# A change to a kernel

A Trainium2 kernel in raw Bass. Each change is traced through the code before it is run; then its result is given, and at the end why.

## The inputs

From the reference program:

~~~python
kernel_name = 'mk_adaln_ffn_d2_seqx_r8_b57a33'
~~~

The reference program's inputs, by name, type and shape:

~~~text
x: float32 [128, 32, 512]
cond_128: float32 [128, 128]
fside_S_0: float32 [32]
L0_cond_weight: float32 [32, 8, 9]
L0_cond_c_weight: float32 [32, 128]
L0_ffn_W_gate: float32 [512, 8]
L0_ffn_b_gate: float32 [8]
L0_ffn_W_e: float32 [8, 512, 512]
L0_ffn_b_e: float32 [8, 512]
L1_cond_W0: float32 [128, 128]
L1_cond_b0: float32 [128]
L1_cond_W1: float32 [128, 128]
L1_cond_b1: float32 [128]
L1_cond_W2: float32 [128, 8]
L1_cond_b2: float32 [8]
L1_cond_weight: float32 [8, 32, 32, 1]
L1_cond_bias_k: float32 [8, 32]
L1_ffn_qweight: int32 [64, 512]
L1_ffn_scales: float32 [512, 1]
L1_ffn_zeros: float32 [512, 1]
L1_ffn_bias: float32 [512]
~~~

## The kernel

This version passes the check below. Parts that the changes do not touch are left out, as marked.

~~~python
from contextlib import ExitStack
import numpy as np
import concourse.bass as bass
from concourse import mybir
F32 = mybir.dt.float32
BF16 = mybir.dt.bfloat16
F32R = mybir.dt.float32r
I32 = mybir.dt.int32
U32 = mybir.dt.uint32
ALU = mybir.AluOpType
ACT = mybir.ActivationFunctionType
AX = mybir.AxisListType
P = 128
N, C, L = 128, 32, 512
SUB = P // C
NG = N // SUB
TAPS, PAD, CG = 9, 4, 8
PH = L // P
B = 32
MH = P // B
SHIFTS = 3
KW = TAPS + 2 * (PH - 1)
E = 8
REGION = P + N * C
NT = (2 * N * C - E) // P + E
SURE = 2 * N * C // P
U = 4
XR = 4
FR = 8
DEPTH = 3
DR = 8
LK = L + 2
NO_PAIR = 1 << 20
EARLY = 8
AHEAD = 4
PRIMED = 4
BLOCKS = N * C // P
PARTS = 4
RS = B + 2
RK = 2 * B + 6
def live(i, n):
    return not isinstance(i, int) or 0 <= i < n
def wait(eng, sem, value):
    if not isinstance(value, int) or value > 0:
        eng.wait_ge(sem, value)
def stepped(eng, step, first, lo, hi, last):
    assert (hi - lo) % U == 0 and lo % U == 0
    for i in range(first, lo):
        step(i, i % U)
    with eng.Fori(0, (hi - lo) // U) as k:
        base = k * U + lo
        for j in range(U):
            step(base + j, j)
    for i in range(hi, last):
        step(i, i % U)
def unrolled(step, first, last):
    for i in range(first, last):
        step(i, i % U)
def ring_count(i, j, ring):
    return (i - j % ring) * (16 // ring) + 16
def build_program(nc, x, cond, fside, conv_w, ctx_w, w_gate, b_gate, w_e, b_e,
                  w0, b0, w1, b1, w2, b2, mix_w, mix_b, qweight, scales, zeros, bias, out):
    ctx = ExitStack()
    with ctx:
        def sb(name, shape, dt=F32):
            return ctx.enter_context(nc.sbuf_tensor(name, shape, dt))
        def sem(name):
            return ctx.enter_context(nc.semaphore(name))
        def dram(name, shape):
            return nc.dram_tensor(name, shape, F32, kind="Internal").ap()
# ... lines 71 to 76 left out
        out_g = out.rearrange("(g s) c l -> g (s c) l", s=SUB)
# ... lines 78 to 81 left out
        token_rows = rows_r[0:RK, :]
        mix_bd = sb("mix_bd", [P, NG, P])
        wq = sb("wq", [P, 4, L], F32R)
        scale_bc = sb("scale_bc", [P, L])
# ... lines 86 to 97 left out
        orow_list = sb("orow_list", [P, 2, LK])
        orow = orow_list[:, :, 0:L]
        ident = sb("ident", [P, P])
        before = sb("before", [P, P], BF16)
# ... lines 102 to 179 left out
        words = sb("words", [P, PH, L], I32)
        wsel = words[0:C, 1:4, :].bitcast(F32).rearrange("o a (b q i) -> o (a b) q i", q=PH, i=C)
        wfull = words[0:C, 0, 0:C * KW].bitcast(F32).rearrange("o (i k) -> o i k", k=KW)
        gate_bias = words[:, 3, 0:NG * E].bitcast(F32).rearrange("p (g e) -> p g e", e=E)
        nib_shift = sb("nib_shift", [P, 1], I32)
        block_i = orow_list[:, 1, 0:BLOCKS * E].rearrange("p (j e) -> p j e", e=E)
        least_n = phases[:, 0, :, :].rearrange("p s l -> p (s l)")[:, 0:BLOCKS * E].rearrange("p (j e) -> p j e", e=E)
        pairs_first = words[:, :, :].bitcast(F32).rearrange("p (a k) n -> p a k n", k=2)
        y_t = we[:, 0:2, :, :].rearrange("p e q n -> p (e q) n")
        found = we[:, 2:6, :, :].rearrange("p e q n -> p (e q) n").rearrange("p (g k) n -> p g k n", k=2)
        high = sb("high", [P, 2, L], F32R)
        low = sb("low", [P, 2, L], F32R)
        zero_row = sb("zero_row", [P, RK])
        ones_r = sb("ones_r", [P, RK], F32R)
        cls_i = sb("cls_i", [P, 1], I32)
        cls_p = sb("cls_p", [P, 1])
        term = sb("term", [P, 4])
        ysum = sb("ysum", [P, FR])
        terms_w = sb("terms_w", [RK, L], F32R)
        lane_i = sb("lane_i", [P, 1], I32)
        odd_i = sb("odd_i", [P, 1], I32)
        odd = sb("odd", [P, 1])
        even = sb("even", [P, 1])
        bank = [ctx.enter_context(nc.psum_tensor(f"bank{i}", [P, 512], F32)) for i in range(4)]
        ps_both = ctx.enter_context(nc.psum_tensor("bank45", [P, 2, 512], F32))
        bank += [ps_both[:, 0, :], ps_both[:, 1, :]]
        bank += [ctx.enter_context(nc.psum_tensor(f"bank{i}", [P, 512], F32)) for i in (6, 7)]
        ps_conv, ps_rank, ps_misc = bank[2:4], bank[6], bank[7]
        ps_exp = bank[2:4]
        ps_w = bank[4:7]
        ps_kernels = bank[0:2]
        gate_out = ps_both[:, :, :].rearrange("t b (q n) -> t (b q) n", q=2)
        ps_mix, ps_lin, ps_terms, ps_low = bank[4:6], bank[0:4], bank[6:8], bank[0:2]
        ident_ready = sem("ident_ready")
        pads_ready = sem("pads_ready")
        consts = sem("consts")
        others_one = sem("others_one")
        mixbd_zero = sem("mixbd_zero")
        mixb_one = sem("mixb_one")
        mixb_split = sem("mixb_split")
        wfull_zero = sem("wfull_zero")
        convw_in = sem("convw_in")
        cond_in = sem("cond_in")
        fs_in = sem("fs_in")
        gate_in = sem("gate_in")
        gate_ident = sem("gate_ident")
        partial_ready = sem("partial_ready")
        bg_in = sem("bg_in")
        mlp_in = sem("mlp_in")
        q_in = sem("q_in")
        be_in = sem("be_in")
        we_in = sem("we_in")
        x_in = [sem(f"x_in{i}") for i in range(XR)]
        dve_taps = sem("dve_taps")
        act_taps = sem("act_taps")
        wT_done = sem("wT_done")
        wconv_ready = sem("wconv_ready")
        condT_done = sem("condT_done")
        condT_ready = sem("condT_ready")
        ctx_mm = sem("ctx_mm")
        gate_sum = sem("gate_sum")
        ctx_ready = sem("ctx_ready")
        gbias_ready = sem("gbias_ready")
        deq = sem("deq")
        act_split = sem("act_split")
        dve_split = sem("dve_split")
        conv_done = sem("conv_done")
# ... lines 247 to 261 left out
        table = sem("table")
        early = sem("early")
        tab_done = sem("tab_done")
        tab_ready = sem("tab_ready")
        head_out = sem("head_out")
        mlp_mm = sem("mlp_mm")
        mlp_ev = sem("mlp_ev")
        mix_out = sem("mix_out")
        mix_in = sem("mix_in")
        list_in = [sem(f"list_in{i}") for i in range(U)]
        lT_ready = sem("lT_ready")
        exp_done = sem("exp_done")
        sum_ready = sem("sum_ready")
        result_ready = sem("result_ready")
        result_out = [sem(f"result_out{i}") for i in range(U)]
        key_ready = sem("key_ready")
        pair_ready = sem("pair_ready")
        scatter2_go = sem("scatter2_go")
        pairs_in = [sem(f"pairs_in{i}") for i in range(FR)]
        first_in = [sem(f"first_in{i}") for i in range(PRIMED)]
        x3_in = [sem(f"x3_in{i}") for i in range(XR)]
        ya_ready = sem("ya_ready")
        y_ready = sem("y_ready")
        mixed_done = sem("mixed_done")
        terms_done = sem("terms_done")
        high_ready = sem("high_ready")
        thigh_ready = sem("thigh_ready")
        low_ready = sem("low_ready")
        tlow_ready = sem("tlow_ready")
        lin_done = sem("lin_done")
        biased_done = sem("biased_done")
        colsum_done = sem("colsum_done")
        scaled_ready = sem("scaled_ready")
        out_ready = sem("out_ready")
        out_out = [sem(f"out_out{i}") for i in range(2)]
        N_CONSTS = 18
        WARM_START = 8
        N_RANK = 10
        N_NIBBLES = N_RANK + 3 + 2 + 4 * 2
        N_DEQ = N_NIBBLES + 3 + 3 + 3
        zeros_t = orow_list[:, 0, :]
        lo1, hi1 = U, NG // 2
        mlp_first = NG - 10
        snap = hi1
        counted = snap - 1
        N_EARLY = 19
        lo2, hi2 = 2 * U, NT // U * U - 2 * U
        block = ctx.enter_context(nc.Block())
        def filled_by(g):
            return EARLY + E * (g + 2)
        def y_of(g):
            return htok[:, g, :] if g < PRIMED else y_t[:, g % FR, :]
        def pick_taps(copy, phases_of, taps_ready):
            for t in range(SHIFTS):
                for p in phases_of:
                    k0 = PH * t - p + PH - 1
                    ins = copy(wsel[:, t * PH + p, :, :], wfull[:, :, k0:k0 + PH].rearrange("o i q -> o q i"))
                ins.then_inc(taps_ready, 1)
        def list_of(a, ja):
            return first_list[a] if isinstance(a, int) and a < len(first_list) else xt[:, ja, :]
        def split_phase(copy, q, jq, jb, samples=slice(0, SUB)):
            return copy(phases[q * C:(q + 1) * C, jb, samples, 1:P + 1],
                        x_quad[jq].rearrange("c s (l q) -> c q s l", q=PH)[:, q, samples, :])
        for_dve, for_act = slice(0, SUB // 2), slice(SUB // 2, SUB)
        @block.sync
        def _(sp):
            sp.dma_start(x_quad[0], x_sub[0]).then_inc(x_in[0], 16)
            sp.wait_ge(wfull_zero, 1)
            for s in range(2):
                rows = slice(s * CG, (s + 1) * CG)
                sp.dma_start(wfull[rows, rows, PH - 1:PH - 1 + TAPS], conv_w[rows]).then_inc(convw_in, 16)
            sp.dma_start(cond_sb[:, :], cond).then_inc(cond_in, 16)
# ... lines 334 to 338 left out
            def load_we(e):
                return sp.dma_start(we[:, bass.ds(e, 1), :, :].rearrange("m a p n -> m (a p n)"),
                                    w_e[bass.ds(e, 1)].rearrange("a (m p) n -> m (a p n)", p=PH)).then_inc(we_in, 16)
            def zero_head(e):
                return sp.dma_start(lists_d[bass.ds(e * REGION, P), :], zeros_t).then_inc(head_out, 16)
# ... lines 344 to 353 left out
            sp.wait_ge(early, N_EARLY)
            for j, s in enumerate(scattered):
                sp.wait_ge(s, 32 * len(range(j, counted, U)))
            row_reg = sp.alloc_register("row_reg")
            def list_step(s, j):
                a = s + U
                if live(a, NT):
                    ja = j
                    if isinstance(a, int) and a == EARLY:
                        sp.wait_ge(head_out, 16 * E)
                        for i, scat in enumerate(scattered):
                            sp.wait_ge(scat, 32 * len(range(i, NG, U)))
                        sp.wait_ge(tab_ready, 2)
                    if isinstance(a, int) and a < EARLY:
                        sp.reg_load(row_reg, tab_early[0:1, 0, a:a + 1])
                    else:
                        sp.reg_load(row_reg, tab[0:1, bass.ds(a - EARLY, 1)])
                    row = sp.snap(row_reg, min_val=0, max_val=E * REGION - P)
                    if isinstance(a, int) and a == XR:
                        sp.wait_ge(act_split, NG)
                        sp.wait_ge(dve_split, NG)
                    if not isinstance(a, int) or a >= XR:
                        wait(sp, lT_ready, a - XR + 1)
                        wait(sp, pair_ready, a - XR + 1)
                    for mh in range(MH):
                        sp.dma_start(list_of(a, ja)[mh * B:(mh + 1) * B, :].rearrange("r (h n) -> r h n", h=MH),
                                     lists_d[bass.ds(row, P), mh * P:(mh + 1) * P].rearrange("(h r) n -> r h n", r=B)
                                     ).then_inc(list_in[ja], 16)
                    sp.dma_start(keys[:, ja, :], lists_d[bass.ds(row, P), L:LK]).then_inc(list_in[ja], 16)
            for s in range(-U, 20):
                list_step(s, s % U)
                if s >= 16:
                    g = s - 16
                    sp.dma_start(htok[:, g, :], x_g[g]).then_inc(x3_in[g % XR], 16)
            stepped(sp, list_step, 20, 20, hi2 - U, NT - U)
            def load_x(a):
                sp.dma_start(xt[:, a % XR, :], x_g[a]).then_inc(x3_in[a % XR], 16)
            def load_pairs(a):
                sp.dma_start(found[:, a % FR, :, :], pairs_g[a]).then_inc(pairs_in[a % FR], 16)
            sp.wait_ge(exp_done, NT)
            for g in range(PRIMED, PRIMED + DEPTH):
                for i, done in enumerate(result_out):
                    sp.wait_ge(done, 16 * len(range(i, min(filled_by(g), NT), U)))
                load_pairs(g)
                sp.wait_ge(lT_ready, len(range(NT)) - (NT - 1 - g) % XR)
                load_x(g)
            def row_step(g, j):
                sp.wait_ge(out_ready, g + 1)
                sp.dma_start(out_g[g], orow[:, j % 2, :]).then_inc(out_out[j % 2], 16)
                a = g + PRIMED + DEPTH
                if a < NG:
                    wait(sp, ya_ready, a - XR + 1)
                    load_x(a)
                    wait(sp, y_ready, a - FR + 1)
                    load_pairs(a)
            unrolled(row_step, 0, NG)
            for s in out_out:
                sp.wait_ge(s, 16 * (NG // 2))
        @block.gpsimd
        def _(pool):
            pool.memset(ident[:, :], 0.0).then_inc(ident_ready, 1)
            pool.wait_ge(ident_ready, 1)
            pool.affine_select(out=ident[:, :], in_=ident[:, :], compare_op=ALU.not_equal, fill=1.0, base=0,
                               pattern=[[-1, P]], channel_multiplier=1).then_inc(ident_ready, 1)
            pool.wait_ge(ident_ready, 2)
            for edge in (0, P + 1):
                pool.memset(phases[:, :, :, edge:edge + 1], 0.0).then_inc(pads_ready, 1)
            for p in range(PH):
                pool.tensor_copy(wg[:, p, E:], ident[:, :]).then_inc(gate_ident, 1)
            pool.memset(before[:, :], 1.0).then_inc(consts, 1)
            pool.wait_ge(consts, 1)
            pool.dma_start(wg[:, :, 0:E], w_gate.rearrange("(m p) e -> m p e", p=PH)).then_inc(gate_in, 16)
            pool.affine_select(out=before[:, :], in_=before[:, :], compare_op=ALU.is_ge, fill=0.0, base=-1,
                               pattern=[[1, P]], channel_multiplier=-1).then_inc(consts, 1)
            pool.memset(ones[:, :], 1.0).then_inc(consts, 1)
            pool.memset(others[:, :], 1.0).then_inc(others_one, 1)
            pool.wait_ge(others_one, 1)
            pool.affine_select(out=others[:, :], in_=others[:, :], compare_op=ALU.is_ge, fill=0.0, base=0,
                               pattern=[[-1, P]], channel_multiplier=1).then_inc(consts, 1)
            exact = dict(allow_small_or_imprecise_dtypes=True)
            pool.iota(iota_e[:, :], pattern=[[1, E]], base=0, channel_multiplier=0, **exact).then_inc(consts, 1)
            pool.iota(region[:, :], pattern=[[REGION, E]], base=P, channel_multiplier=0, **exact).then_inc(consts, 1)
            pool.iota(rank_init[:, 0:E], pattern=[[REGION, E]], base=P, channel_multiplier=0, **exact).then_inc(consts, 1)
            pool.memset(rank_init[:, E:], 0.0).then_inc(consts, 1)
            pool.iota(lane[:, :], pattern=[[0, 1]], base=0, channel_multiplier=1, **exact).then_inc(consts, 1)
            pool.iota(lane_i[:, :], pattern=[[0, 1]], base=0, channel_multiplier=1).then_inc(consts, 1)
            pool.memset(zero_row[:, :], 0.0).then_inc(consts, 1)
            pool.memset(prefix[:, :, :], 0.0).then_inc(consts, 1)
            pool.iota(slot_e[:, :, :], pattern=[[1, EARLY], [0, E]], base=0, channel_multiplier=0, **exact).then_inc(consts, 1)
            pool.memset(one_row[:, :], 1.0).then_inc(consts, 1)
            pool.iota(block_i, pattern=[[1, BLOCKS], [0, E]], base=1, channel_multiplier=0, **exact).then_inc(consts, 1)
# ... lines 445 to 454 left out
            def scatter_step(g, j):
                wait(pool, tok_ready, g + 1)
                wait(pool, key_ready, g + 1)
                wait(pool, rowi_ready, g + 1)
                pool.sem_inc(scatter_go, 1)
                for k in range(2):
                    pool.indirect_dma_start(lists_d, bass.IndirectOffsetOnAxis(ap=row_i[:, j, k:k + 1], axis=0),
                                            token_list[:, j, :], None, bounds_check=E * REGION - 1,
                                            oob_is_err=False).then_inc(scattered[j], 16)
            stepped(pool, scatter_step, 0, lo1, hi1, NG)
            for s in range(NT):
                if s < PARTS:
                    pool.memset(token_rows[:, s * N * C // PARTS:(s + 1) * N * C // PARTS].bitcast(F32), 1.0).then_inc(mixb_one, 1)
                elif s < 2 * PARTS:
                    groups = slice((s - PARTS) * NG // PARTS, (s - PARTS + 1) * NG // PARTS)
                    pool.memset(mix_bd[:, groups, :], 0.0).then_inc(mixbd_zero, 1)
                pool.wait_ge(result_ready, s + 1)
                pool.wait_ge(pair_ready, s + 1)
                if s == EARLY:
                    for i, done in enumerate(result_out):
                        pool.wait_ge(done, 16 * len(range(i, EARLY, U)))
                pool.sem_inc(scatter2_go, 1)
# ... lines 477 to 479 left out
                for g in range(PRIMED):
                    if s == filled_by(g) + 2:
                        pool.wait_ge(deq, N_DEQ)
                        for i, done in enumerate(result_out):
                            pool.wait_ge(done, 16 * len(range(i, filled_by(g), U)))
                        wait(pool, y_ready, g - 1)
                        pool.dma_start(pairs_first[:, g % 2, :, :], pairs_g[g]).then_inc(first_in[g], 16)
            for a in range(PRIMED, NG):
                pool.wait_ge(x3_in[a % XR], ring_count(a, a % U, XR))
                pool.wait_ge(pairs_in[a % FR], (a - PRIMED) // FR * 16 + 16)
                pool.wait_ge(y_ready, a)
                wait(pool, out_ready, a - FR + 1)
                pool.tensor_tensor(y_of(a), xt[:, a % XR, :], found[:, a % FR, 0, :], ALU.add).then_inc(ya_ready, 1)
        @block.scalar
        def _(act):
            act.wait_ge(wfull_zero, 1)
            for s in range(2, C // CG):
                rows = slice(s * CG, (s + 1) * CG)
                act.dma_start(wfull[rows, rows, PH - 1:PH - 1 + TAPS], conv_w[rows]).then_inc(convw_in, 16)
            act.dma_start(bg_bc[:, :], b_gate.rearrange("(a e) -> a e", a=1).to_broadcast((P, E))).then_inc(bg_in, 16)
# ... lines 500 to 552 left out
            def step2(s, j):
                a = s
                if live(a, NT):
                    wait(act, sum_ready, a + 1)
                    wait(act, result_out[j], (a - j) * (16 // U))
                    act.activation(ring_b[:, j, :], ring_a[:, j % 2, :], ACT.Relu, scale=0.5).then_inc(result_ready, 1)
            def store_mix():
                act.wait_ge(mlp_ev, 11)
                act.wait_ge(mixb_split, 3)
                act.dma_start(mixb_d[0], mixb_hi[:, :].bitcast(F32)).then_inc(mix_out, 16)
                act.dma_start(mixb_d[1], mixb_lo[:, :].bitcast(F32)).then_inc(mix_out, 16)
                act.dma_start(mix_d, mix_sb[:, :, :]).then_inc(mix_out, 16)
            def load_mix_bias():
                act.wait_ge(mix_out, 48)
                act.wait_ge(mixb_one, PARTS)
                for half in range(2):
                    pair = 2 * B + 2 * half
                    act.dma_start(token_rows[pair:pair + 2, :].bitcast(F32),
                                  mixb_d[half:half + 1].rearrange("a n c -> a (n c)").to_broadcast((2, N * C))).then_inc(mix_in, 16)
            def load_mix(s):
                act.wait_ge(mixbd_zero, PARTS)
                rows = slice(s * C, (s + 1) * C)
                act.dma_start(mix_bd[rows, :, rows],
                              mix_d.rearrange("(g s) i o -> s i g o", s=SUB)[s]).then_inc(mix_in, 16)
            for s in range(lo2):
                step2(s, s % U)
                act.dma_start(words[s:P:8, :, :], qweight.rearrange("(q w) n -> w q n", q=PH)).then_inc(q_in, 16)
                if s == 1:
                    act.dma_start(scale_bc[:, :], scales.rearrange("n a -> a n").to_broadcast((P, L))).then_inc(q_in, 16)
                if s == 3:
                    act.dma_start(zero_bc[:, :], zeros.rearrange("n a -> a n").to_broadcast((P, L))).then_inc(q_in, 16)
# ... lines 584 to 593 left out
            def high_sums(g):
                wait(act, terms_done, g + 1)
                act.copy(token_rows[0:RS, g * P:(g + 1) * P], ps_terms[g % 2][0:RS, 0:P]).then_inc(thigh_ready, 1)
            def high_part(a):
                wait(act, mixed_done, a + 1)
                wait(act, lin_done, a - 1)
                act.copy(high[:, a % 2, :], ps_mix[a % 2][:, :]).then_inc(high_ready, 1)
            stepped(act, step2, 28, 28, hi2, hi2)
            for s in range(hi2, NT):
# ... lines 603 to 619 left out
        def _(dve):
            def split_x(a, ja):
                wait(dve, x_in[ja], ring_count(a, ja, XR))
                wait(dve, conv_done, a - 1)
                split_phase(dve.tensor_copy, 0, ja, ja % 2)
                split_phase(dve.tensor_copy, 1, ja, ja % 2)
            def split_third(ja):
                split_phase(dve.tensor_copy, 2, ja, ja % 2, for_dve).then_inc(dve_split, 1)
# ... lines 628 to 639 left out
            def deq_step(ins):
                deqs[0] += 1
                ins.then_inc(deq, 1)
                dve.wait_ge(deq, deqs[0])
            def odd_even():
                deq_step(dve.tensor_scalar(odd_i[:, :], lane_i[:, :], 1, None, ALU.bitwise_and))
                deq_step(dve.tensor_copy(odd[:, :], odd_i[:, :]))
                deq_step(dve.tensor_scalar(even[:, :], odd[:, :], -1.0, 1.0, ALU.mult, ALU.add))
            def nibble_shifts():
                dve.wait_ge(q_in, 16 * (8 + 3))
                deq_step(dve.tensor_scalar(nib_shift[:, :], lane_i[:, :], 7, None, ALU.bitwise_and))
                deq_step(dve.tensor_scalar(nib_shift[:, :], nib_shift[:, :], 2, None, ALU.logical_shift_left))
            def nibbles(first):
                nibble = orow[:, 1, :].bitcast(I32)
                for q in (first, first + 1):
                    deq_step(dve.tensor_scalar(nibble, words[:, q, :], nib_shift[:, 0:1], 15, ALU.logical_shift_right, ALU.bitwise_and))
                    deq_step(dve.tensor_copy(wq[:, q, :], nibble))
            def rank_masks():
                deq_step(dve.tensor_scalar(ones_r[:, :], zero_row[:, :], 1.0, None, ALU.add))
                deq_step(dve.tensor_scalar(cls_i[:, :], lane_i[:, :], 1, None, ALU.logical_shift_right))
                deq_step(dve.tensor_copy(cls_p[:, :], cls_i[:, :]))
                deq_step(dve.tensor_scalar(term[:, 3:4], cls_p[:, :], 0.0, -1.0, ALU.is_equal, ALU.mult))
                deq_step(dve.tensor_scalar(term[:, 0:1], cls_p[:, :], float(B // 2), -1.0, ALU.is_equal, ALU.mult))
                deq_step(dve.tensor_tensor(term[:, 0:1], term[:, 0:1], term[:, 3:4], ALU.add))
                deq_step(dve.tensor_scalar(term[:, 1:2], cls_p[:, :], float(B), None, ALU.is_equal))
                deq_step(dve.tensor_scalar(term[:, 3:4], cls_p[:, :], float(B + 1), None, ALU.is_equal))
                deq_step(dve.tensor_tensor(term[:, 1:2], term[:, 1:2], term[:, 3:4], ALU.add))
                deq_step(dve.tensor_scalar(term[:, 2:3], cls_p[:, :], float(B + 2), None, ALU.is_equal))
# ... lines 668 to 670 left out
            def rank_sums():
                dve.wait_ge(colsum_done, 1)
                deq_step(dve.tensor_tensor(full, ps_low[0][0:RK, :], scale_bc[0:RK, :], ALU.mult))
                deq_step(dve.scalar_tensor_tensor(full, zero_bc[0:RK, :], float(-L), full, ALU.mult, ALU.add))
                deq_step(dve.tensor_scalar(full, full, term[0:RK, 1:2], None, ALU.mult))
            def rank_rows():
                deq_step(dve.scalar_tensor_tensor(full, zero_bc[0:RK, :], term[0:RK, 0:1], full, ALU.mult, ALU.add))
                deq_step(dve.scalar_tensor_tensor(full, bias_bc[0:RK, :], term[0:RK, 2:3], full, ALU.mult, ALU.add))
                deq_step(dve.tensor_copy(full_high.bitcast(F32R), full))
            def rank_split():
                deq_step(dve.tensor_tensor(full_low, full, full_high, ALU.subtract))
                deq_step(dve.tensor_scalar(full, full_high, even[0:RK, 0:1], None, ALU.mult))
                deq_step(dve.scalar_tensor_tensor(terms_w[:, :], full_low, odd[0:RK, 0:1], full, ALU.mult, ALU.add))
# ... lines 684 to 686 left out
            def context_columns():
# ... lines 688 to 695 left out
                dve.tensor_tensor(gate_bias[:, :, :], ctx_col[:, :].rearrange("p (g a) -> p g a", a=1).to_broadcast((P, NG, E)),
                                  bank[0][:, 0:E].rearrange("p (a e) -> p a e", a=1).to_broadcast((P, NG, E)), ALU.mult).then_inc(gbias_ready, 1)
                dve.wait_ge(gbias_ready, 1)
                dve.wait_ge(bg_in, 16)
                dve.tensor_tensor(gate_bias[:, :, :], gate_bias[:, :, :],
                                  bg_bc[:, :].rearrange("p (a e) -> p a e", a=1).to_broadcast((P, NG, E)), ALU.add).then_inc(gbias_ready, 1)
            def mix_softmax(step):
# ... lines 703 to 709 left out
                if step == 4:
                    dve.wait_ge(mlp_ev, 6)
                    dve.reciprocal(att_r[:, :], att_s[:, :]).then_inc(mlp_ev, 1)
                    dve.wait_ge(mlp_ev, 7)
                    dve.tensor_scalar(att_n[:, :], att_x[:, :], att_r[:, 0:1], None, ALU.mult).then_inc(mlp_ev, 1)
                if step == 6:
                    dve.wait_ge(mlp_mm, 4)
                    dve.tensor_copy(attT[:, :], ps_misc[0:E, 0:N]).then_inc(mlp_ev, 1)
            def step1(g, j):
# ... lines 719 to 731 left out
                if live(b, NG):
                    wait(dve, rank_done, b + 1)
                    dve.tensor_tensor(picked[:, :, :], masks[:, :, :],
                                      ps_rank[:, 0:E].rearrange("p (a e) -> p a e", a=1).to_broadcast((P, 2, E)), ALU.mult).then_inc(picked_ready, 1)
                if isinstance(g, int) and b == counted - 1:
                    early_op(dve.tensor_scalar(tint[:, :], ps_rank[:, E:2 * E], 0.0, None, ALU.add))
# ... lines 738 to 768 left out
            def early_op(*stage):
                for ins in stage:
                    ins.then_inc(early, 1)
                n_early[0] += len(stage)
            def early_wait():
                dve.wait_ge(early, n_early[0])
# ... lines 775 to 813 left out
            def step1_late(g, j):
                step1(g, j)
                if snap <= g <= snap + 10:
                    early_table(g - snap)
            def transpose_list(a, ja):
                wait(dve, list_in[ja], (a - ja) * (80 // XR) + 80)
                wait(dve, exp_done, a - AHEAD + 1)
                dve.transpose(lT[:, ja, :].rearrange("m (p h r) -> m h p r", p=PH, h=MH),
                              list_of(a, ja).rearrange("r (h p l) -> r h p l", h=MH, p=PH)).then_inc(lT_ready, 1)
                wait(dve, result_out[ja], 16 * ((a - DR - ja) // U + 1))
                dve.scalar_tensor_tensor(pair_i[:, a % DR:a % DR + 1], keys[:, ja, 1:2], slot_expert[:, a:a + 1],
                                         keys[:, ja, 0:1], ALU.not_equal, ALU.add).then_inc(pair_ready, 1)
            def add_bias(s, j):
                if isinstance(s, int) and s < EARLY:
                    expert = dve.value_load(tab_early[0:1, 1, s:s + 1], min_val=0, max_val=E - 1)
                else:
                    expert = dve.value_load(tab[1:2, bass.ds(s - EARLY, 1)], min_val=0, max_val=E - 1)
                wait(dve, exp_done, s + 1)
                wait(dve, result_ready, s - 1)
                dve.tensor_tensor(ring_a[:, j % 2, :], ps_exp[j % 2][:, :],
                                  be_bc[:, bass.ds(expert, 1), :].rearrange("p a n -> p (a n)"), ALU.add).then_inc(sum_ready, 1)
# ... lines 835 to 853 left out
            def then(*stage):
                for ins in stage:
                    ins.then_inc(table, 1)
                n[0] += len(stage)
                dve.wait_ge(table, n[0])
# ... lines 859 to 865 left out
            then(dve.tensor_reduce(below[:, :], least_n, AX.X, ALU.add))
            then(dve.scalar_tensor_tensor(below_ok[:, :], below[:, :], lane[:, 0:1], one_row[:, :], ALU.is_le, ALU.mult, accum_out=block_at[:, :]),
                 dve.tensor_scalar(used[:, :], below[:, BLOCKS - 1:BLOCKS], lane[:, 0:1], None, ALU.is_gt))
            transpose_list(4, 0)
            add_bias(2, 2)
            then(dve.tensor_scalar(prefix[:, 0, E:], late_n[:, :], block_at[:, 0:1], None, ALU.is_gt),
                 dve.scalar_tensor_tensor(least[:, :], late_n[:, :], block_at[:, 0:1], one_row[:, 0:E], ALU.min, ALU.mult, accum_out=blocks_done[:, :]))
            then(dve.tensor_tensor(prefix[:, 1, E:], prefix[:, 0, E:], prefix[:, 0, E - 1:2 * E - 1], ALU.add),
                 dve.tensor_tensor(turn[:, :], lane[:, :], blocks_done[:, :], ALU.subtract))
            for k in (1, 2):
                then(dve.tensor_tensor(prefix[:, k + 1, E:], prefix[:, k, E:], prefix[:, k, E - (1 << k):2 * E - (1 << k)], ALU.add))
            then(dve.scalar_tensor_tensor(fits[:, :], prefix[:, 3, E:], turn[:, 0:1], one_row[:, 0:E], ALU.is_le, ALU.mult, accum_out=expert_at[:, :]))
            then(dve.scalar_tensor_tensor(shift_row[:, :], iota_e[:, :], expert_at[:, 0:1], offs[:, :], ALU.is_equal, ALU.mult, accum_out=row_at[:, :]))
            then(dve.scalar_tensor_tensor(row_at[:, :], block_at[:, :], float(P), row_at[:, :], ALU.mult, ALU.add),
                 dve.tensor_tensor(tab_f[:, 1:2], expert_at[:, :], used[:, :], ALU.mult),
                 dve.tensor_copy(tab_f[:, 2:3], used[:, :]))
            then(dve.tensor_tensor(tab_f[:, 0:1], row_at[:, :], used[:, :], ALU.mult))
            dve.sem_inc(tab_ready, 1)
            transpose_list(5, 1)
# ... lines 885 to 888 left out
            def copy_mix(k):
                dve.wait_ge(mlp_mm, 5 + k)
                src = ps_kernels[k][:, :].rearrange("n (o i) -> n i o", i=C)
                dve.tensor_copy(mix_sb[:, :, k * 16:k * 16 + 16], src).then_inc(mlp_ev, 1)
            def split_mix_bias():
                dve.wait_ge(mlp_mm, 7)
                dve.tensor_copy(mixb_sb[:, :], ps_misc[:, 0:C]).then_inc(mixb_split, 1)
                dve.tensor_copy(mixb_hi[:, :], ps_misc[:, 0:C]).then_inc(mixb_split, 1)
                dve.wait_ge(mixb_split, 2)
                dve.tensor_tensor(mixb_lo[:, :], mixb_sb[:, :], mixb_hi[:, :].bitcast(F32), ALU.subtract).then_inc(mixb_split, 1)
# ... lines 899 to 906 left out
            def step2(s, j):
                if live(s + AHEAD - 2, NT):
                    transpose_list(s + AHEAD - 2, (j + AHEAD - 2) % U)
                if isinstance(s, int) and s in side_work:
                    side_work[s]()
                if live(s, NT):
                    add_bias(s, j)
            def scale_bank(c):
                wait(dve, lin_done, c + 1)
                scaled = ps_lin[c % U][:, :]
                dve.tensor_tensor(scaled, scaled, scale_bc[:, :], ALU.mult).then_inc(scaled_ready, 1)
            def low_sums(g):
                wait(dve, thigh_ready, g + 1)
                lows = token_rows[B:RS, g * P:(g + 1) * P]
                dve.tensor_tensor(lows, ps_terms[g % 2][B:RS, 0:P], lows.bitcast(F32), ALU.subtract).then_inc(tlow_ready, 1)
            def low_part(b):
                wait(dve, high_ready, b + 1)
                wait(dve, lin_done, b - 1)
                dve.tensor_tensor(low[:, b % 2, :], ps_mix[b % 2][:, :], high[:, b % 2, :].bitcast(F32), ALU.subtract).then_inc(low_ready, 1)
            def seam():
                low_sums(1)
                scale_bank(0)
            def out_row(d):
                wait(dve, biased_done, d + 1)
                wait(dve, out_out[d % 2], (d - d % 2) * 8)
                dve.tensor_tensor(orow[:, d % 2, :], ps_lin[d % U][:, :], y_of(d), ALU.add).then_inc(out_ready, 1)
            def finish_y(a):
                wait(dve, ya_ready, a + 1)
                wait(dve, terms_done, a - FR + 1)
                dve.scalar_tensor_tensor(y_of(a), y_of(a), 1.0, found[:, a % FR, 1, :], ALU.mult, ALU.add,
                                         accum_out=ysum[:, a % FR:a % FR + 1]).then_inc(y_ready, 1)
            def pair_step(a):
                if a == 2:
                    low_part(a)
                scale_bank(a - 1)
                out_row(a - 2)
                if PRIMED < a + 2 < NG:
                    finish_y(a + 2)
                if a > 2:
                    low_part(a)
                low_part(a + 1)
                low_sums(a)
                low_sums(a + 1)
                out_row(a - 1)
                if a + 2 == PRIMED:
                    scale_bank(a)
                    finish_y(a + 2)
                if a + 3 < NG:
                    finish_y(a + 3)
                if a + 2 != PRIMED:
                    scale_bank(a)
            def first_y(g):
                def add_pairs():
                    dve.wait_ge(x3_in[g % XR], 16)
                    dve.wait_ge(first_in[g], 16)
                    dve.tensor_tensor(htok[:, g, :], htok[:, g, :], pairs_first[:, g % 2, 0, :], ALU.add).then_inc(ya_ready, 1)
                    dve.wait_ge(ya_ready, g + 1)
                    dve.scalar_tensor_tensor(htok[:, g, :], htok[:, g, :], 1.0, pairs_first[:, g % 2, 1, :], ALU.mult, ALU.add,
                                             accum_out=ysum[:, g:g + 1]).then_inc(y_ready, 1)
                return add_pairs
            def first_low():
                dve.wait_ge(mix_in, 16 * (2 + SUB))
                low_part(0)
            def second_low():
                low_sums(0)
                low_part(1)
            side_work = {6: split_mix_bias, 9: rank_masks, 10: odd_even, 11: nibble_shifts, 12: lambda: nibbles(0), 13: lambda: nibbles(2),
                         17: rank_sums, 18: rank_rows, 19: rank_split, 61: first_low, 64: second_low, NT - 1: seam}
            for g in range(PRIMED):
                side_work[filled_by(g) + 5] = first_y(g)
            unrolled(step2, 6, NT)
            assert deqs[0] == N_DEQ
            for a in range(2, NG, 2):
                pair_step(a)
            scale_bank(NG - 1)
            out_row(NG - 2)
            out_row(NG - 1)
        @block.tensor
        def _(pe):
            def warm_up(times):
                for _ in range(times):
                    pe.transpose(bank[0][:, 0:P], ident[:, :], ident[:, :])
            pe.wait_ge(ident_ready, 2)
            warm_up(3 * WARM_START)
            for t in range(SHIFTS):
                pe.wait_ge(dve_taps, t + 1)
                pe.wait_ge(act_taps, t + 1)
                for p in range(PH):
                    mm = pe.transpose(ps_w[t][:, p * C:(p + 1) * C],
                                      wsel[:, t * PH + p, :, :].rearrange("o q i -> o (q i)"), ident[0:C, 0:C])
                mm.then_inc(wT_done, 1)
            pe.wait_ge(cond_in, 32)
            pe.transpose(ps_misc[:, 0:N], cond_sb[:, :], ident[:, :]).then_inc(condT_done, 1)
            pe.transpose(ps_misc[:, N:N + C], cw_sb[:, :], ident[0:C, 0:C]).then_inc(condT_done, 1)
            def context_products():
                pe.wait_ge(condT_ready, 2)
                pe.matmul(ps_misc[:, 0:N], cwT[:, :, :].rearrange("k s c -> k (s c)"), condT[:, :], start=True, stop=True).then_inc(ctx_mm, 1)
                pe.wait_ge(gate_in, 16)
                pe.wait_ge(consts, N_CONSTS)
                for p in range(PH):
                    mm = pe.matmul(bank[0][:, 0:E], one_row[:, 0:1].to_broadcast((P, P)), wg[:, p, 0:E],
                                   start=(p == 0), stop=(p == PH - 1))
                mm.then_inc(gate_sum, 1)
            def mix_layers(step):
                if step == 0:
                    pe.wait_ge(mlp_in, 16 * 8)
                    pe.matmul(ps_misc[:, 0:N], w0_sb[:, :], condT[:, :], start=True, stop=True).then_inc(mlp_mm, 1)
                if step == 1:
                    pe.wait_ge(mlp_ev, 1)
                    pe.matmul(ps_misc[:, 0:N], w1_sb[:, :], g0[:, :], start=True, stop=True).then_inc(mlp_mm, 1)
                if step == 2:
                    pe.wait_ge(mlp_ev, 2)
                    pe.matmul(ps_misc[:, 0:E], g1[:, :], w2_sb[:, :], start=True, stop=True).then_inc(mlp_mm, 1)
                if step == 5:
                    pe.wait_ge(mlp_ev, 8)
                    pe.transpose(ps_misc[0:E, 0:N], att_n[:, :], ident[:, :]).then_inc(mlp_mm, 1)
                if step in (7, 8):
                    k = step - 7
                    pe.wait_ge(mlp_ev, 9)
                    pe.matmul(ps_kernels[k][:, :], attT[:, :], mixw_sb[:, k * 512:(k + 1) * 512], start=True, stop=True).then_inc(mlp_mm, 1)
                if step == 9:
                    pe.matmul(ps_misc[:, 0:C], attT[:, :], mixb_w[:, :], start=True, stop=True).then_inc(mlp_mm, 1)
            def count_ranks(a, ja):
                wait(pe, chosen_ready, a + 1)
                wait(pe, picked_ready, a)
                if isinstance(a, int) and a == counted:
                    pe.wait_ge(early, 1)
                if isinstance(a, int) and a == 0:
                    pe.wait_ge(consts, N_CONSTS)
                    pe.matmul(ps_rank[:, 0:2 * E], one_row[0:1, 0:1].to_broadcast((1, P)), rank_init[:, :], start=True, stop=False, skip_group_check=True)
                else:
                    pe.matmul(ps_rank[:, 0:E], others[:, :], chosen[:, (ja - 1) % U, :], start=False, stop=False, skip_group_check=True)
                pe.matmul(ps_rank[:, 0:E], before[:, :], chosen[:, ja, :], start=False, stop=False, skip_group_check=True)
                pe.matmul(ps_rank[:, E:2 * E], ones[:, :], chosen[:, ja, :], start=False, stop=True, skip_group_check=True).then_inc(rank_done, 1)
            def gate_and_rows(a, ja):
                wait(pe, hT_ready, a + 1)
                wait(pe, partial_ready, a)
                wait(pe, tok_ready, a)
                if isinstance(a, int) and a == 0:
                    pe.wait_ge(gate_in, 16)
                    pe.wait_ge(gate_ident, PH)
                    pe.wait_ge(consts, N_CONSTS)
                for p in range(PH):
                    mm = pe.matmul(gate_out[:, p, 0:E + P], hT[:, ja % 2, p * P:(p + 1) * P], wg[:, p, :], start=True, stop=True)
                mm.then_inc(tok_done, 1)
            def step1(g, j):
                if live(g, NG):
                    wait(pe, act_split, g + 1)
                    wait(pe, dve_split, g + 1)
                    wait(pe, hT_ready, g - 1)
                    if isinstance(g, int) and g == 0:
                        pe.wait_ge(wconv_ready, SHIFTS)
                    for s in range(SUB):
                        for t in range(SHIFTS):
                            mm = pe.matmul(ps_conv[j % 2][:, s * P:(s + 1) * P], phases[:, j % 2, s, t:t + P],
                                           wconv[:, t, :, :].rearrange("k p o -> k (p o)"),
                                           start=(t == 0), stop=(t == SHIFTS - 1))
                    mm.then_inc(conv_done, 1)
                if isinstance(g, int) and g == 0:
                    context_products()
                for_rank = (count_ranks, g - 2, (j - 2) % U)
                for_gate = (gate_and_rows, g - 1, (j - 1) % U)
                last = isinstance(g, int) and g == NG
                for part, a, ja in (for_gate, for_rank) if last else (for_rank, for_gate):
                    if live(a, NG):
                        part(a, ja)
                if isinstance(g, int) and g >= mlp_first:
                    mix_layers(g - mlp_first)
            stepped(pe, step1, 0, lo1, hi1, NG)
            def product(s, j):
                if isinstance(s, int) and s < EARLY:
                    expert = pe.value_load(tab_early[0:1, 1, s:s + 1], min_val=0, max_val=E - 1)
                else:
                    expert = pe.value_load(tab[1:2, bass.ds(s - EARLY, 1)], min_val=0, max_val=E - 1)
                wait(pe, lT_ready, s + 1)
                wait(pe, sum_ready, s - 1)
                for p in range(PH):
                    mm = pe.matmul(ps_exp[j % 2][:, :], lT[:, j, p * P:(p + 1) * P],
                                   we[:, bass.ds(expert, 1), p, :].rearrange("m a n -> m (a n)"),
                                   start=(p == 0), stop=(p == PH - 1))
                mm.then_inc(exp_done, 1)
            def step2(s, j):
                if isinstance(s, int) and s >= SURE:
                    in_use = pe.value_load(tab[2:3, s - EARLY:s - EARLY + 1], min_val=0, max_val=1)
                    with pe.If(in_use > 0):
                        product(s, j)
                    with pe.Else():
                        pe.matmul(bank[0][:, 0:E], ident[:, :], ident[:, 0:E], start=True, stop=True).then_inc(exp_done, 1)
                else:
                    product(s, j)
                if isinstance(s, int) and s == 15:
                    pe.wait_ge(deq, N_NIBBLES)
                    for q in range(PH):
                        mm = pe.matmul(ps_low[0][0:RK, :], ones_r[:, :], wq[:, q, :], start=(q == 0), stop=(q == 3))
                    mm.then_inc(colsum_done, 1)
            gate_and_rows(NG - 1, (NG - 1) % U)
            pe.wait_ge(early, N_EARLY)
# ... lines 1104 to 1107 left out
            count_ranks(NG - 1, (NG - 1) % U)
            for s in range(2, 5):
                product(s, s % U)
            pe.wait_ge(tab_ready, 1)
            pe.transpose(ps_misc[0:3, 256:256 + P], tab_f[:, :], ident[:, :]).then_inc(tab_done, 1)
            pe.matmul(ps_misc[:, 256 + P:256 + 2 * P], tab_f[:, 1:2].to_broadcast((P, P)), ident[:, :], start=True, stop=True).then_inc(tab_done, 1)
            for s in range(5, EARLY):
                product(s, s % U)
            pe.wait_ge(tab_ready, 2)
            def mix_group(a):
                wait(pe, y_ready, a + 1)
                wait(pe, low_ready, a - 1)
                for q in range(4):
                    mm = pe.matmul(ps_mix[a % 2][:, q * P:(q + 1) * P], y_of(a)[:, q * P:(q + 1) * P],
                                   mix_bd[:, a, :], start=True, stop=True)
                mm.then_inc(mixed_done, 1)
            def sum_terms(a):
                wait(pe, tlow_ready, a - 1)
                pe.matmul(ps_terms[a % 2][0:RS, 0:P], ysum[:, a % FR:a % FR + 1].to_broadcast((P, RS)),
                          mix_bd[:, a, :], start=True, stop=True).then_inc(terms_done, 1)
            def linear(g, j):
                wait(pe, high_ready, g + 1)
                wait(pe, out_ready, g - 3)
                if g == 2:
                    pe.wait_ge(sum_ready, NT)
                for q in range(PH):
                    pe.matmul(ps_lin[j][:, :], high[:, j % 2, q * P:(q + 1) * P], wq[:, q, :],
                              start=(q == 0), stop=False, skip_group_check=True)
                wait(pe, low_ready, g + 1)
                for q in range(PH):
                    mm = pe.matmul(ps_lin[j][:, :], low[:, j % 2, q * P:(q + 1) * P], wq[:, q, :],
                                   start=False, stop=(q == PH - 1), skip_group_check=True)
                mm.then_inc(lin_done, 1)
            def add_terms(c):
                wait(pe, tlow_ready, c + 1)
                wait(pe, scaled_ready, c + 1)
                pe.matmul(ps_lin[c % U][:, :], token_rows[:, c * P:(c + 1) * P], terms_w[:, :],
                          start=False, stop=True, skip_group_check=True).then_inc(biased_done, 1)
            def pair_step(a):
                if a >= PRIMED:
                    mix_group(a)
                    mix_group(a + 1)
                    sum_terms(a)
                sum_terms(a + 1)
                add_terms(a - 1)
                linear(a, a % U)
                linear(a + 1, (a + 1) % U)
                add_terms(a)
            stepped(pe, step2, lo2, 16, hi2 - U, hi2 - U)
            for s in range(hi2 - U, NT):
                step2(s, s % U)
                if s == 58:
                    pe.wait_ge(mix_in, 16 * (2 + SUB))
                    pe.wait_ge(deq, N_DEQ)
                    mix_group(0)
                    sum_terms(0)
                if s == 61:
                    mix_group(1)
                    sum_terms(1)
            linear(0, 0)
            mix_group(2)
            sum_terms(2)
            linear(1, 1)
            mix_group(3)
            add_terms(0)
            for a in range(2, NG, 2):
                pair_step(a)
            add_terms(NG - 1)
_INS = ['x', 'cond_128', 'fside_S_0', 'L0_cond_weight', 'L0_cond_c_weight', 'L0_ffn_W_gate', 'L0_ffn_b_gate',
        'L0_ffn_W_e', 'L0_ffn_b_e', 'L1_cond_W0', 'L1_cond_b0', 'L1_cond_W1', 'L1_cond_b1', 'L1_cond_W2',
        'L1_cond_b2', 'L1_cond_weight', 'L1_cond_bias_k', 'L1_ffn_qweight', 'L1_ffn_scales', 'L1_ffn_zeros',
        'L1_ffn_bias']
def kernel(**inputs):
    import concourse.bacc as bacc
    from concourse.bass_utils import run_bass_kernel_spmd
    nc = bacc.Bacc("TRN2", target_bir_lowering=False, num_devices=1)
    arrays, args = {}, []
    for name in _INS:
        a = np.ascontiguousarray(inputs[name])
        arrays[f"in_{name}"] = a
        args.append(nc.dram_tensor(f"in_{name}", a.shape, mybir.dt.from_np(a.dtype), kind="ExternalInput").ap())
    result = nc.dram_tensor("out", (N, C, L), F32, kind="ExternalOutput").ap()
    build_program(nc, *args, result)
    r = run_bass_kernel_spmd(nc, [arrays], core_ids=[0])
    return r.results[0]["out"]
~~~

## The check

Each version is built for the chip and then run in the instruction-level simulator with its race detector on. The run must end, and the outputs must be finite and agree with the reference within bounds. A version can fail by a data race, a semaphore race, a deadlock, NaN or inf, wrong values, a read of memory that it has not written, or a refusal by the build. The simulator fills memory that was never written with NaN and refuses most reads of bytes that still belong to an earlier tile.

## Change 1, to the kernel above

~~~diff
--- before.py
+++ after.py
@@ -210,6 +210,7 @@
         ps_kernels = bank[0:2]
         gate_out = ps_both[:, :, :].rearrange("t b (q n) -> t (b q) n", q=2)
         ps_mix, ps_lin, ps_terms, ps_low = bank[4:6], bank[0:4], bank[6:8], bank[0:2]
+        last_bank = [ps_lin[(NG - 1) % U], ps_lin[NG % U]]
         ident_ready = sem("ident_ready")
         pads_ready = sem("pads_ready")
         consts = sem("consts")
@@ -292,6 +293,10 @@
         biased_done = sem("biased_done")
         colsum_done = sem("colsum_done")
         scaled_ready = sem("scaled_ready")
+        last_ready = sem("last_ready")
+        last_y = sem("last_y")
+        half_scaled = sem("half_scaled")
+        half_out = sem("half_out")
         out_ready = sem("out_ready")
         out_out = [sem(f"out_out{i}") for i in range(2)]
         N_CONSTS = 18
@@ -406,9 +411,13 @@
                     load_x(a)
                     wait(sp, y_ready, a - FR + 1)
                     load_pairs(a)
-            unrolled(row_step, 0, NG)
-            for s in out_out:
-                sp.wait_ge(s, 16 * (NG // 2))
+            unrolled(row_step, 0, NG - 1)
+            for half in range(2):
+                cols = slice(half * L // 2, (half + 1) * L // 2)
+                sp.wait_ge(half_out, half + 1)
+                sp.dma_start(out_g[NG - 1][:, cols], orow[:, (NG - 1) % 2, cols]).then_inc(out_out[(NG - 1) % 2], 16)
+            for i, s in enumerate(out_out):
+                sp.wait_ge(s, 16 * (NG // 2 + i))
         @block.gpsimd
         def _(pool):
             pool.memset(ident[:, :], 0.0).then_inc(ident_ready, 1)
@@ -978,9 +987,17 @@
             assert deqs[0] == N_DEQ
             for a in range(2, NG, 2):
                 pair_step(a)
-            scale_bank(NG - 1)
+            halves = [slice(half * L // 2, (half + 1) * L // 2) for half in range(2)]
+            dve.wait_ge(last_ready, 1)
+            dve.tensor_tensor(y_of(NG - 1), y_of(NG - 1), ps_mix[0][:, :], ALU.add).then_inc(last_y, 1)
             out_row(NG - 2)
-            out_row(NG - 1)
+            dve.wait_ge(last_y, 1)
+            dve.wait_ge(out_out[(NG - 1) % 2], 16 * (NG // 2 - 1))
+            for half, cols in enumerate(halves):
+                dve.wait_ge(lin_done, NG + half)
+                dve.tensor_tensor(last_bank[half][:, cols], last_bank[half][:, cols], scale_bc[:, cols], ALU.mult).then_inc(half_scaled, 1)
+                dve.wait_ge(half_scaled, half + 1)
+                dve.tensor_tensor(orow[:, (NG - 1) % 2, cols], last_bank[half][:, cols], y_of(NG - 1)[:, cols], ALU.add).then_inc(half_out, 1)
         @block.tensor
         def _(pe):
             def warm_up(times):
@@ -1138,6 +1155,25 @@
                     mm = pe.matmul(ps_lin[j][:, :], low[:, j % 2, q * P:(q + 1) * P], wq[:, q, :],
                                    start=False, stop=(q == PH - 1), skip_group_check=True)
                 mm.then_inc(lin_done, 1)
+            def last_terms():
+                pe.wait_ge(tlow_ready, NG)
+                pe.wait_ge(low_ready, NG - 1)
+                pe.matmul(ps_mix[0][:, :], token_rows[:, (NG - 1) * P:NG * P], terms_w[:, :],
+                          start=True, stop=True).then_inc(last_ready, 1)
+            def last_linear():
+                wait(pe, high_ready, NG)
+                wait(pe, low_ready, NG)
+                for half in range(2):
+                    wait(pe, out_ready, NG - U + half)
+                    bank = last_bank[half]
+                    cols = slice(half * L // 2, (half + 1) * L // 2)
+                    for part in (high, low):
+                        for q in range(PH):
+                            mm = pe.matmul(bank[:, cols], part[:, (NG - 1) % 2, q * P:(q + 1) * P], wq[:, q, cols],
+                                           start=(part is high and q == 0), stop=(part is low and q == PH - 1), skip_group_check=True)
+                    mm.then_inc(lin_done, 1)
+                    if half == 0:
+                        add_terms(NG - 2)
             def add_terms(c):
                 wait(pe, tlow_ready, c + 1)
                 wait(pe, scaled_ready, c + 1)
@@ -1151,8 +1187,12 @@
                 sum_terms(a + 1)
                 add_terms(a - 1)
                 linear(a, a % U)
-                linear(a + 1, (a + 1) % U)
-                add_terms(a)
+                if a + 2 < NG:
+                    linear(a + 1, (a + 1) % U)
+                    add_terms(a)
+                else:
+                    last_terms()
+                    last_linear()
             stepped(pe, step2, lo2, 16, hi2 - U, hi2 - U)
             for s in range(hi2 - U, NT):
                 step2(s, s % U)
@@ -1172,7 +1212,6 @@
             add_terms(0)
             for a in range(2, NG, 2):
                 pair_step(a)
-            add_terms(NG - 1)
 _INS = ['x', 'cond_128', 'fside_S_0', 'L0_cond_weight', 'L0_cond_c_weight', 'L0_ffn_W_gate', 'L0_ffn_b_gate',
         'L0_ffn_W_e', 'L0_ffn_b_e', 'L1_cond_W0', 'L1_cond_b0', 'L1_cond_W1', 'L1_cond_b1', 'L1_cond_W2',
         'L1_cond_b2', 'L1_cond_weight', 'L1_cond_bias_k', 'L1_ffn_qweight', 'L1_ffn_scales', 'L1_ffn_zeros',
~~~

### Trace

1. The diff in order.
   - `last_bank = [ps_lin[(NG - 1) % U], ps_lin[NG % U]]`. With NG=32 and U=4 this is bank 3 and bank 0.
   - Four new semaphores: `last_ready`, `last_y`, `half_scaled`, `half_out`.
   - SP: `row_step` runs for rows 0..30. Row 31 is stored in two column halves on `out_out[1]`. The final waits become 16*(16+i).
   - DVE tail: `scale_bank(31)` and `out_row(31)` are removed. Added are `y_of(31) += ps_mix[0]`, then per half a scale and an add into `orow[:, 1, cols]`.
   - PE: `last_terms` writes bank 4. `last_linear` writes bank 3 columns 0:256 and bank 0 columns 256:512, with `add_terms(30)` between them.
   - PE `pair_step(30)`: these two replace `linear(31)` and `add_terms(30)`. The final `add_terms(31)` is removed.

2. Names and scopes. `last_linear` assigns `bank` locally, and `warm_up` and the `Else` branch of `step2` use the outer list. A local in a nested function does not rebind the outer name. `add_terms` is defined after `last_linear` but is looked up at call time, inside `pair_step`. `for part in (high, low)` iterates the two SBUF tensors, so `part is high` and `part is low` select as meant. `slice(half * L // 2, (half + 1) * L // 2)` gives 0:256 and 256:512.

3. Does the arithmetic still equal the old one? Before: (high·wq + low·wq)·scale + token_rows·terms_w + y. Now: `ps_mix[0]` = token_rows[31]·terms_w, y becomes y + that, and out = lin·scale + y. Only the order of the fp32 additions differs. Both halves sum all four q for high and low, and each output column is covered by exactly one half.

4. `last_terms` on bank 4. Its previous user is `mix_group(30)`, since 30%2=0. Readers are ACT `high_part(30)` and DVE `low_part(30)`. Could either still be reading? `pe.wait_ge(low_ready, NG - 1)` asks for 31, and the 31st increment is `low_part(30)`, which itself waited `high_ready` 31. Both readers are finished. ACT's `high_part(31)` reads bank 5, a different bank.

5. Operands of `last_terms`. `token_rows[:, 3968:4096]` rows 0:34 come from ACT's `act.copy(...)` (thigh 32), then DVE rewrites rows 32:34 in `low_sums(31)`; `tlow_ready` 32 covers both. The bias rows and `terms_w` are covered by `mix_in` and `deq` waits at s==58. K is RK=70, N is 512 fp32, exactly one bank, with `start=True, stop=True`.

6. Can PE hang before that? DVE `pair_step(30)` runs scale 29, out 28, low_part 30 and 31, low_sums 30 and 31, out 29, scale 30. `low_part(31)` needs `lin_done` 30, which `linear(29)` gives in `pair_step(28)`. `low_sums(31)` needs ACT's thigh 32, which needs `terms_done` 32, issued by `sum_terms(31)` ahead of `last_terms`. All of it is upstream. The ACT lines that call `high_part` and `high_sums` are left out at 603 to 619; the diff changes nothing there, and the printed bodies wait for no removed increment.

7. `last_linear` half 0: `high_ready` 32, `low_ready` 32, `out_ready` 28. Bank 3 was last used by row 27, read by `out_row(27)`, whose increment is the 28th. Half 1: `out_ready` 29 means `out_row(28)` has read bank 0. DVE performs it early in its `pair_step(30)`, after `scale_bank(29)` and `biased_done` 29. Neither wait is short.

8. `add_terms(30)` between the halves needs `tlow_ready` 31 and `scaled_ready` 31. The latter is `scale_bank(30)`, which needs `lin_done` 31, from `linear(30)`. DVE reaches it after `out_row(29)`: `biased_done` 30 comes from `add_terms(29)`, and `out_out[1]` must be 28*8=224, the 14 stores of rows 1..27. There is no cycle, because DVE's first new wait, `last_ready`, comes after `scale_bank(30)`, and PE issues `last_terms` without needing `scaled_ready` 31.

9. Accumulation bits. The Trainium skill's PSUM page says a starting matmul clears the bits of its entire 2 KiB bank in the quadrants written. Does that hurt a partial result? Half 0 starts in bank 3, half 1 in bank 0, while row 30 still needs accumulation in bank 2. No start occurs in bank 2 after `linear(30)`, so `add_terms(30)` adds onto the scaled data. Within each half, only the first of eight matmuls has `start`. The stale columns in banks 3 and 0 are never read.

10. In-place write of `y_of(31)` (y_t slot 7). Its earlier PE reader is `mix_group(31)`; `mixed_done` 32 feeds `high_part(31)`, and DVE `low_part(31)` waited `high_ready` 32. The earlier DVE writer `finish_y(31)` is ordered by `y_ready` 32 into the same chain, so this is not a same-engine read without a semaphore. One input is PSUM and one is SBUF, within the one-PSUM-input rule for VectorE. The later read follows `dve.wait_ge(last_y, 1)`.

11. DVE against PE on banks. `out_row(30)` reads bank 2 after `biased_done` 31, while PE may write bank 0. Half 0 is scaled in bank 3 after `lin_done` 32; PE is then on bank 2 or bank 0. Had both halves shared a bank, this would collide; the choice of `ps_lin[NG % U]` separates them. Half 1 waits `lin_done` 33, PE's last write. Counts: rows 0..30 give 31, then 32 and 33, all from PE's in-order matmuls. `half_scaled` is waited at 1 and 2 before each PSUM read-back.

12. `orow` and the stores. `out_row(30)` waits `out_out[0]` = 240, the 15 even rows 0..28. The half writes wait `out_out[1]` ≥ 16*15 = 240, the odd rows 1..29, also 15. Could the half stores' increments meet that wait? SP issues them only after `half_out`, which DVE raises after its wait. The first half's DMA reads columns 0:256 while DVE writes 256:512, so the bytes are disjoint. Both DMAs share a semaphore in flight, which the DMA page warns about for intermediate values; the only later wait is the full total, 16*17 = 272 = 15+2 stores. `out_out[0]` ends at 256 = 16 stores.

13. Removed increments: `out_ready` 32, `scaled_ready` 32, `biased_done` 32. Printed waits reach at most `out_ready` 31 (SP row 30), 29 on PE and 24 on Pool; `scaled_ready` 31; `biased_done` 31. `row_step(31)` loaded nothing, since a=38 is past NG. None is orphaned.

14. Weighing. No fault appears in ordering, counts, operands or arithmetic. The riskiest new access is `last_terms` overwriting bank 4, closed by `pe.wait_ge(low_ready, NG - 1)`; next is the in-place scale of bank 3 beside PE's second half, closed by the separate bank in `last_bank`. The forecast is that the version builds, finishes and agrees with the reference.

Verdict before the run: it passes the check (chance of passing: 92 in 100).

### Result

The version passed the check. It also gave the right result on a Trainium2 chip.

## Why change 1 passed

A near version failed with a data race:

~~~text
PsumBankConflict: PSUM bank conflict (core 0): DVE READ(bank3) and the earlier PE WRITE(bank3) both use PSUM bank 3, partitions 0-31, and nothing orders them: the earlier instruction is PE instruction #1392 and engine DVE is only synchronized with PE instructions through #1384.
Prior Instruction I-9133 :  PE Matmult out=[dt.float32@bank3_set+256:[[512, 128], [1, 256]]] in=[dt.float32r@wq_set+1792:[[2048, 128], [1, 256]], dt.float32r@low_set+896:[[1024, 128], [1, 128]]] start_tensor_calc=False stop_tensor_calc=True tile_size=(128, 128) tile_position=(0, 0)  update:S[lin_done]++1
[cut]
~~~

From that version to this one:

~~~diff
--- before.py
+++ after.py
@@ -211,4 +211,5 @@
         gate_out = ps_both[:, :, :].rearrange("t b (q n) -> t (b q) n", q=2)
         ps_mix, ps_lin, ps_terms, ps_low = bank[4:6], bank[0:4], bank[6:8], bank[0:2]
+        last_bank = [ps_lin[(NG - 1) % U], ps_lin[NG % U]]
         ident_ready = sem("ident_ready")
         pads_ready = sem("pads_ready")
@@ -987,5 +988,4 @@
             for a in range(2, NG, 2):
                 pair_step(a)
-            last = ps_lin[(NG - 1) % U]
             halves = [slice(half * L // 2, (half + 1) * L // 2) for half in range(2)]
             dve.wait_ge(last_ready, 1)
@@ -996,7 +996,7 @@
             for half, cols in enumerate(halves):
                 dve.wait_ge(lin_done, NG + half)
-                dve.tensor_tensor(last[:, cols], last[:, cols], scale_bc[:, cols], ALU.mult).then_inc(half_scaled, 1)
+                dve.tensor_tensor(last_bank[half][:, cols], last_bank[half][:, cols], scale_bc[:, cols], ALU.mult).then_inc(half_scaled, 1)
                 dve.wait_ge(half_scaled, half + 1)
-                dve.tensor_tensor(orow[:, (NG - 1) % 2, cols], last[:, cols], y_of(NG - 1)[:, cols], ALU.add).then_inc(half_out, 1)
+                dve.tensor_tensor(orow[:, (NG - 1) % 2, cols], last_bank[half][:, cols], y_of(NG - 1)[:, cols], ALU.add).then_inc(half_out, 1)
         @block.tensor
         def _(pe):
@@ -1162,9 +1162,9 @@
                           start=True, stop=True).then_inc(last_ready, 1)
             def last_linear():
-                bank = ps_lin[(NG - 1) % U]
                 wait(pe, high_ready, NG)
-                wait(pe, out_ready, NG - 4)
                 wait(pe, low_ready, NG)
                 for half in range(2):
+                    wait(pe, out_ready, NG - U + half)
+                    bank = last_bank[half]
                     cols = slice(half * L // 2, (half + 1) * L // 2)
                     for part in (high, low):
~~~

The riskiest point is DVE scaling the finished half of row 31 while PE still multiplies the other half. `last_bank = [ps_lin[(NG - 1) % U], ps_lin[NG % U]]` keeps the halves in banks 3 and 0. When DVE passes `dve.wait_ge(lin_done, NG + half)` at 32, PE may still be writing columns 256:512, now in bank 0.

The near version used `ps_lin[(NG - 1) % U]` for both halves. Its message names a DVE read of bank 3 against PE's write `bank3_set+256`, the matmul that updates `lin_done`. DVE was synchronized only through #1384, and #1392 is eight later: the eight matmuls of half 1. The DVE instruction is likely half 0's scaling or its add into `orow`.

Disjoint columns do not help. The rule is in the message and in the Trainium skill's PSUM page, which has two engines on one bank and quadrant collide whatever columns they touch.

The second bank needs its own release. `wait(pe, out_ready, NG - U + half)` gives 29 for half 1, so `out_row(28)` has finished reading bank 0. Row 30's pending sum sits in bank 2, which no later `start` touches.

`last_terms` overwrites bank 4 only after `pe.wait_ge(low_ready, NG - 1)`, when `low_part(30)` has read it.

The trace in hindsight. Step 11 decided it: "Had both halves shared a bank, this would collide" is what the near version's message shows. Step 7 closes the release of bank 0.

One phrase of step 11 is false: "PE is then on bank 2 or bank 0". `out_row(30)` comes first on DVE and waits for `biased_done` 31, so `add_terms(30)` has finished and any remaining PE write is in bank 0. The conclusion stands.

The other numbers recount correctly: 28 and 29 for `out_ready`, 224 and 240, 272 as 17 stores, 256 as 16.

Step 6 leaned on the omitted ACT lines that call `high_part` and `high_sums`; the run settles that they reach group 31. The chip run gave the right result.

To carry over. When a final matmul is split into column halves so that VectorE can start on the first, check that the halves lie in different PSUM banks and that the extra bank's previous reader is waited for.
